# A change to a kernel

A Trainium2 kernel in Tile for eight cores. Each change is traced through the code before it is run; then its result is given, and at the end why.

## The inputs

From the reference program:

~~~python
kernel_name = 'mk_decoder_preln_d1_seqx_r8_658dee'
~~~

The reference program's inputs, by name, type and shape, before any split over the cores:

~~~text
x: bfloat16 [2, 512, 128]
ctx_768: bfloat16 [2, 32, 96]
L0_attn_W_attn: bfloat16 [128, 384]
L0_attn_b_attn: bfloat16 [384]
L0_attn_W_proj: bfloat16 [128, 128]
L0_attn_b_proj: bfloat16 [128]
L0_xattn_Wq: bfloat16 [128, 1024]
L0_xattn_Wk: bfloat16 [96, 1024]
L0_xattn_Wv: bfloat16 [96, 1024]
L0_xattn_Wo: bfloat16 [1024, 128]
L0_xattn_bo: bfloat16 [128]
L0_ffn_router_w: bfloat16 [8, 128]
L0_ffn_gate_w: bfloat16 [8, 352, 128]
L0_ffn_up_w: bfloat16 [8, 352, 128]
L0_ffn_down_w: bfloat16 [8, 128, 352]
~~~

## The kernel

This version passes the check below.

~~~python
import math
from concourse import mybir
import concourse.bass as bass
F32 = mybir.dt.float32
F32R = mybir.dt.float32r
F16 = mybir.dt.float16
BF = mybir.dt.bfloat16
U32 = mybir.dt.uint32
ACT = mybir.ActivationFunctionType
ALU = mybir.AluOpType
AX = mybir.AxisListType
EPS = 1e-5
RS8 = 8.0 ** -0.5
def input_shard_spec():
    eight = ("core_a", "core_b", "hbm")
    four = ("core_b", "hbm")
    return {
        "x": ("core_a", None, None),
        "ctx_768": ("core_a", None, None),
        "L0_xattn_Wq": (None, four),
        "L0_xattn_Wk": (None, four),
        "L0_xattn_Wv": (None, four),
        "L0_xattn_Wo": (four, None),
        "L0_ffn_gate_w": (eight, None, None),
        "L0_ffn_up_w": (eight, None, None),
        "L0_ffn_down_w": (eight, None, None),
    }
def kernel(tc, ins, outs):
    nc = tc.nc
    E = mybir.EngineType
    with tc.sbuf_pool(name="sb", bufs=1) as sb, tc.psum_pool(name="psM", bufs=3) as psM, \
            tc.psum_pool(name="psW", bufs=1) as psW:
        with tc.manual_schedule(engines={E.PE, E.DVE, E.Activation, E.Pool, E.SP}):
            body(tc, nc, ins, outs[0], sb, psM, psW)
def body(tc, nc, ins, out, sb, psM, psW):
    V, S, G, T = nc.vector, nc.scalar, nc.gpsimd, nc.tensor
    D = nc.sync
    x = ins["x"][0]
    groups = [list(range(8))]
    WT = 1088
    AB = 272
    def t(name, shape, dt):
        return sb.tile(shape, dt, name=name)
    def pm(shape, dt, name):
        return psM.tile(shape, dt, name=name, tag="m")
    wqkv = t("wqkv", [128, 384], BF)
    D.dma_start(out=wqkv[:], in_=ins["L0_attn_W_attn"][:, :])
    xk = t("xk", [128, 4, 128], BF)
    for a in range(2):
        D.dma_start(out=xk[:, 2 * a:2 * a + 2, :],
                    in_=x[256 * a:256 * a + 256, :].rearrange("(k p) d -> p k d", k=2))
    pid_a = S.partition_id()
    xo = t("xo", [128, 1, 128], BF)
    S.dma_start(out=xo[:], in_=x.rearrange("(p j) d -> p j d", j=4)[:, bass.ds(pid_a % 4, 1), :])
    S.preload_act_table_set("natural_log_exp_and_others")
    brow = t("brow", [1, 640], BF)
    D.dma_start(out=brow[:, 0:384], in_=ins["L0_attn_b_attn"][None, :])
    ctx = t("ctx", [32, 96], BF)
    D.dma_start(out=ctx[:], in_=ins["ctx_768"][0])
    rw = t("rw", [8, 128], BF)
    D.dma_start(out=rw[:], in_=ins["L0_ffn_router_w"][:, :])
    cwq = t("cwq", [128, 256], BF)
    D.dma_start(out=cwq[:], in_=ins["L0_xattn_Wq"][:, :])
    gn = t("gn", [88, 4, 128], BF)
    un = t("un", [88, 4, 128], BF)
    dn = t("dn", [128, 352], BF)
    D.dma_start(out=gn[:], in_=ins["L0_ffn_gate_w"][0].rearrange("(c p) h -> p c h", c=4))
    D.dma_start(out=un[:], in_=ins["L0_ffn_up_w"][0].rearrange("(c p) h -> p c h", c=4))
    cwk = t("cwk", [96, 256], BF)
    D.dma_start(out=cwk[:], in_=ins["L0_xattn_Wk"][:, :])
    cwv = t("cwv", [96, 256], BF)
    D.dma_start(out=cwv[:], in_=ins["L0_xattn_Wv"][:, :])
    cwo = t("cwo", [128, 2, 128], BF)
    D.dma_start(out=cwo[:], in_=ins["L0_xattn_Wo"].rearrange("(c p) f -> p c f", c=2))
    D.dma_start(out=dn[:], in_=ins["L0_ffn_down_w"][0])
    wp = t("wp", [128, 128], BF)
    D.dma_start(out=wp[:], in_=ins["L0_attn_W_proj"][:, :])
    D.dma_start(out=brow[:, 384:512], in_=ins["L0_attn_b_proj"][None, :])
    D.dma_start(out=brow[:, 512:640], in_=ins["L0_xattn_bo"][None, :])
    bq, bv, bp, bo = brow[:, 0:128], brow[:, 256:384], brow[:, 384:512], brow[:, 512:640]
    idf = t("idf", [128, 128], F32)
    G.memset(idf[:], 0.0)
    G.affine_select(out=idf[:], in_=idf[:], compare_op=ALU.not_equal, fill=1.0, base=0,
                    pattern=[[-1, 128]], channel_multiplier=1)
    m3 = t("m3", [128, 4, 4], F32)
    G.memset(m3[:], 1.0)
    G.affine_select(out=m3[:], in_=m3[:], compare_op=ALU.is_ge, fill=0.0, base=0,
                    pattern=[[-8, 4], [-32, 4]], channel_multiplier=1)
    G.affine_select(out=m3[:], in_=m3[:], compare_op=ALU.is_ge, fill=0.0, base=7,
                    pattern=[[8, 4], [32, 4]], channel_multiplier=-1)
    mall = t("mall", [128, 4, 32], BF)
    G.memset(mall[:], 1.0)
    G.affine_select(out=mall[:], in_=mall[:], compare_op=ALU.is_ge, fill=0.0, base=0,
                    pattern=[[1, 4], [4, 32]], channel_multiplier=-1)
    iot = t("iot", [128, 8], F32)
    G.iota(iot[:], pattern=[[1, 8]], base=0, channel_multiplier=0, allow_small_or_imprecise_dtypes=True)
    kvd = t("kvd", [128, 4, 64], F16)
    G.memset(kvd[:], 0.0)
    wt = t("wt", [128, WT], BF)
    G.memset(wt[96:128, 960:1088], 0.0)
    pid_g = G.partition_id()
    mj = t("mj", [128, 1, 32], BF)
    G.tensor_copy(mj[:], mall[:, bass.ds(pid_g % 4, 1), :])
    zb = t("zb", [128, 512], BF)
    V.memset(zb[:], 0.0)
    cst = t("cst", [128, 2], F32)
    V.memset(cst[:, 0:1], EPS)
    V.memset(cst[:, 1:2], math.log(RS8))
    eps, lrs = cst[:, 0:1], cst[:, 1:2]
    onesr = t("onesr", [1, 128], BF)
    V.memset(onesr[:], 1.0)
    idb = t("idb", [128, 128], BF)
    idh = t("idh", [128, 128], F16)
    idr = t("idr", [128, 128], F32R)
    cm = t("cm", [128, 128], BF)
    V.tensor_copy(idb[:], idf[:])
    V.tensor_scalar(out=cm[:], in0=idf[:], scalar1=-1.0 / 128, scalar2=None, op0=ALU.add)
    P = [t(f"P{kb}", [128, 16, 128], BF) for kb in range(4)]
    V.memset(P[1][:, :, 0:32], 0.0)
    msk = t("msk", [128, 4], F32)
    V.tensor_reduce(out=msk[:], in_=m3[:], op=ALU.add, axis=AX.X)
    V.tensor_copy(idr[:], idf[:])
    V.tensor_copy(idh[:], idf[:])
    vh = t("vh", [128, 4, 16, 9], F16)
    V.memset(vh[:, :, :, 8:9], 1.0)
    G.memset(P[2][:, :, 0:64], 0.0)
    G.memset(P[3][:, :, 0:96], 0.0)
    wb = psW.tile([128, 512], F32, name="wb")
    def warm(n):
        for _ in range(n):
            T.matmul(wb[:], lhsT=zb[:, 0:128], rhs=zb[:], start=True, stop=True)
    st = t("st", [128, 5, 6], F32)
    mv = t("mv", [128, 5, 2], F32)
    lnv = t("lnv", [128, 5], F32)
    rsq = t("rsq", [128, 1], F32)
    rk8 = t("rk8", [128, 4], F32)
    rk = t("rk", [128, 4], F32)
    xT = t("xT", [128, 512], F32R)
    xoT = t("xoT", [128, 128], F32R)
    wc = t("wc", [128, 384], F32R)
    kT = t("kT", [128, 512], F32R)
    qr = t("qr", [128, 128], F32R)
    qz = t("qz", [128, 4, 128], F32R)
    pw0 = pm([128, 256], F32, "pw0")
    pw1 = pm([128, 128], F32, "pw1")
    pxo = pm([128, 128], BF, "pxo")
    with tc.psum_pool(name="psE", bufs=4) as psE:
        def pe(shape, dt, name):
            return psE.tile(shape, dt, name=name, tag="e")
        warm(4)
        T.matmul(pw0[:], lhsT=cm[:], rhs=wqkv[:, 128:384], start=True, stop=True)
        T.matmul(pw1[:], lhsT=cm[:], rhs=wqkv[:, 0:128], start=True, stop=True)
        V.tensor_copy(wc[:, 128:256], pw0[:, 0:128])
        pxt = [pe([128, 2, 128], BF, f"pxt{a}") for a in range(2)]
        for a in range(2):
            for b in range(2):
                T.transpose(pxt[a][:, b, :], xk[:, 2 * a + b, :], idb[:])
        T.transpose(pxo[:], xo[:, 0, :], idb[:])
        S.copy(xT[:, 0:256], pxt[0][:].rearrange("p a b -> p (a b)"))
        S.copy(wc[:, 0:128], pw1[:])
        S.copy(xT[:, 256:512], pxt[1][:].rearrange("p a b -> p (a b)"))
        S.copy(xoT[:], pxo[:])
        V.bn_stats(st[:, 0, :], xk[:, 0, :])
        V.bn_stats(st[:, 1, :], xk[:, 1, :])
        V.bn_stats(st[:, 4, :], xo[:, 0, :])
        V.bn_stats(st[:, 2, :], xk[:, 2, :])
        V.bn_aggr(mv[:, 4, :], st[:, 4, :])
        V.bn_stats(st[:, 3, :], xk[:, 3, :])
        S.activation(out=lnv[:, 4:5], in_=mv[:, 4, 1:2], func=ACT.Ln, bias=eps)
        S.activation(out=rsq[:], in_=lnv[:, 4:5], func=ACT.Exp, scale=-0.5)
        for kb in range(4):
            V.bn_aggr(mv[:, kb, :], st[:, kb, :])
        pk = [pe([128, 256], F32, f"pk{a}") for a in range(2)]
        T.matmul(pk[0][:], lhsT=wc[:, 128:256], rhs=xT[:, 0:256], start=True, stop=True)
        pqr = pm([128, 128], F32, "pqr")
        T.matmul(pk[1][:], lhsT=wc[:, 128:256], rhs=xT[:, 256:512], start=True, stop=True)
        T.matmul(pqr[:], lhsT=xoT[:], rhs=wc[:, 0:128], start=True, stop=True)
        S.copy(kT[:, 0:256], pk[0][:])
        V.tensor_scalar(out=qr[:], in0=pqr[:], scalar1=rsq[:], scalar2=None, op0=ALU.mult)
        pq = [pe([128, 1, 128], F32, f"pq{a}") for a in range(2)]
        for a in range(2):
            T.matmul(pq[a][:, 0, :], lhsT=bq, rhs=onesr[:], start=True, stop=False)
        for a in range(2):
            T.matmul(pq[a][:, 0, :], lhsT=qr[:], rhs=idr[:], start=False, stop=True)
        S.activation(out=lnv[:, 0:4], in_=mv[:, 0:4, 1], func=ACT.Ln, bias=eps)
        S.activation(out=rk8[:], in_=lnv[:, 0:4], func=ACT.Exp, scale=-0.5, bias=lrs)
        V.tensor_tensor(out=qz[:, 0:2, :], in0=pq[0][:].to_broadcast([128, 2, 128]),
                        in1=msk[:, 0:2].rearrange("p (c o) -> p c o", o=1).to_broadcast([128, 2, 128]), op=ALU.mult)
        for c in (2, 3):
            S.activation(out=qz[:, c, :], in_=pq[1][:, 0, :], func=ACT.Copy, scale=msk[:, c:c + 1])
        V.tensor_copy(kT[:, 256:512], pk[1][:])
        S.activation(out=rk[:], in_=lnv[:, 0:4], func=ACT.Exp, scale=-0.5)
        V.tensor_copy(wc[:, 256:384], pw0[:, 128:256])
    ctT = t("ctT", [96, 32], BF)
    cqt = t("cqt", [128, 2, 128], F16)
    rwt = t("rwt", [128, 8], BF)
    rc = t("rc", [128, 8], F32)
    bT = t("bT", [128, 128], F32)
    ab = t("ab", [128, AB], F16)
    bvc = t("bvc", [128, 1], BF)
    boc = t("boc", [128, 1], F32)
    aba = t("aba", [128, 8, AB], F16)
    abo = t("abo", [128, 4, AB], F16)
    wta = t("wta", [128, 8, WT], BF)
    every = t("every", [128, 8, 128], BF)
    def acc(o, lhsT, rhs, start=False):
        T.matmul(o, lhsT=lhsT, rhs=rhs, start=start, stop=False, skip_group_check=True)
    def scores(kb, a):
        nq = 128 - 32 * kb
        ss = psS.tile([128, 2, 512], F32, name=f"ss{kb}{a}", tag="S")
        for r in range(2):
            rr = slice(64 * a + 32 * r, 64 * a + 32 * r + 32)
            T.matmul(ss[:, r, 0:4 * nq], lhsT=kT[rr, 128 * kb:128 * kb + 128], rhs=qz[rr, :, 32 * kb:128],
                     start=True, stop=True)
        S.activation(out=P[kb][:, 8 * a:8 * a + 8, 32 * kb:128].rearrange("p (r c) q -> p r c q", r=2),
                     in_=ss[:, :, 0:4 * nq].rearrange("p r (c q) -> p r c q", c=4), func=ACT.Exp,
                     scale=rk8[:, kb:kb + 1])
    def diag(kb, a, E):
        dg = P[kb][:, 8 * a:8 * a + 8, 32 * kb:32 * kb + 32]
        E.tensor_tensor(out=dg, in0=dg, in1=mj[:].to_broadcast([128, 8, 32]), op=ALU.mult)
    def av(kb, a, first, last):
        for h in range(8 * a, 8 * a + 8):
            T.matmul(pav[:, h, :], lhsT=P[kb][:, h, :], rhs=vh[:, kb, h, :],
                     start=first and h == 0, stop=last, skip_group_check=True)
    seq = [(kb, a) for kb in (1, 0, 2, 3) for a in range(2)]
    with tc.psum_pool(name="psS", bufs=2) as psS:
        scores(*seq[0])
        diag(*seq[0], G)
        scores(*seq[1])
        diag(*seq[1], G)
        pv = pm([128, 4, 16, 8], F32, "pv")
        for kb in range(4):
            T.matmul(pv[:, kb].rearrange("p h d -> p (h d)"), lhsT=xT[:, 128 * kb:128 * kb + 128],
                     rhs=wc[:, 256:384], start=True, stop=True)
        V.tensor_tensor(out=vh[:, :, :, 0:8], in0=pv[:],
                        in1=rk[:].rearrange("p (k a b) -> p k a b", a=1, b=1).to_broadcast([128, 4, 16, 8]),
                        op=ALU.mult)
        pct = pm([128, 40], BF, "pct")
        T.transpose(pct[0:96, 0:32], ctx[:], idb[0:32, 0:32])
        T.transpose(pct[:, 32:40], rw[:], idb[0:8, 0:8])
        V.tensor_copy(ctT[:], pct[0:96, 0:32])
        V.tensor_copy(rwt[:], pct[:, 32:40])
        scores(*seq[2])
        diag(*seq[2], G)
        pqt = pm([128, 2, 128], F32, "pqt")
        for c in range(2):
            T.matmul(pqt[:, c, :], lhsT=cwq[:, 128 * c:128 * c + 128], rhs=cm[:], start=True, stop=True)
        V.tensor_copy(cqt[:], pqt[:])
        pgu = pm([128, 704], BF, "pgu")
        for c in range(4):
            T.transpose(pgu[:, 88 * c:88 * c + 88], gn[:, c, :], idb[0:88, 0:88])
        for c in range(4):
            T.transpose(pgu[:, 352 + 88 * c:440 + 88 * c], un[:, c, :], idb[0:88, 0:88])
        V.tensor_copy(wt[:, 0:704], pgu[:])
        scores(*seq[3])
        diag(*seq[3], G)
        pav = pm([128, 16, 9], F32, "pav")
        av(*seq[0], True, False)
        pkv = pm([128, 4, 32], F32, "pkv")
        for c in range(2):
            T.matmul(pkv[:, c, :], lhsT=cwk[:, 128 * c:128 * c + 128], rhs=ctT[:], start=True, stop=True)
            T.matmul(pkv[:, 2 + c, :], lhsT=cwv[:, 128 * c:128 * c + 128], rhs=ctT[:], start=True, stop=True)
        V.tensor_copy(kvd[0:64, :, 0:32], pkv[0:64, :, :])
        V.tensor_copy(kvd[64:128, :, 32:64], pkv[64:128, :, :])
        scores(*seq[4])
        av(*seq[1], False, False)
        diag(*seq[4], V)
        pab = pm([128, 3, 128], F32, "pab")
        for c in range(2):
            T.matmul(pab[:, 2, 64 * c:64 * c + 64], lhsT=cwo[:, c, :], rhs=kvd[:, 2 + c, :], start=True, stop=True)
        for c in range(2):
            T.matmul(pab[:, 0, 64 * c:64 * c + 64], lhsT=cqt[:, c, :], rhs=kvd[:, c, :], start=True, stop=True)
        for c in range(2):
            T.matmul(pab[64 * c:64 * c + 64, 1, :], lhsT=kvd[:, 2 + c, :], rhs=cwo[:, c, :], start=True, stop=True)
        V.tensor_copy(bT[:], pab[:, 2, :])
        V.tensor_scalar(out=ab[:, 0:128], in0=pab[:, 0, :], scalar1=0.125, scalar2=None, op0=ALU.mult)
        V.tensor_copy(ab[:, 128:256], pab[:, 1, :])
        pcol = pm([128, 10], F32, "pcol")
        T.matmul(pcol[:, 0:8], lhsT=cm[:], rhs=rwt[:], start=True, stop=True)
        T.matmul(pcol[:, 8:9], lhsT=bv, rhs=onesr[:, 0:1], start=True, stop=True)
        T.matmul(pcol[:, 9:10], lhsT=bo, rhs=onesr[:, 0:1], start=True, stop=True)
        V.tensor_copy(rc[:], pcol[:, 0:8])
        scores(*seq[5])
        diag(*seq[5], V)
        V.tensor_copy(bvc[:], pcol[:, 8:9])
        V.tensor_copy(boc[:], pcol[:, 9:10])
        bvb = bvc[:].to_broadcast([128, 128])
        av(*seq[2], False, False)
        pbr = pm([128, 8], F32, "pbr")
        T.matmul(pbr[:], lhsT=bT[:], rhs=rc[:], start=True, stop=True)
        V.tensor_copy(ab[:, 256:264], pbr[:])
        V.tensor_tensor(out=ab[:, 264:272], in0=pbr[:], in1=ab[:, 256:264], op=ALU.subtract)
        scores(*seq[6])
        pdn = pm([128, 3, 128], BF, "pdn")
        for c, n in ((0, 128), (1, 128), (2, 96)):
            T.transpose(pdn[0:n, c, :], dn[:, 128 * c:128 * c + n], idb[:])
        V.tensor_copy(wt[:, 704:960], pdn[:, 0:2, :].rearrange("p a b -> p (a b)"))
        V.tensor_copy(wt[0:96, 960:1088], pdn[0:96, 2, :])
        diag(*seq[6], V)
        scores(*seq[7])
        diag(*seq[7], V)
        av(*seq[3], False, False)
        av(*seq[4], False, False)
        av(*seq[5], False, False)
    with tc.collective(replica_groups=groups, shared_outs=[aba[:], wta[:], every[:]], sems=3) as cc, \
            tc.psum_pool(name="psT", bufs=4) as psT:
        s0, s1, s2 = cc.sems
        cc.remote_dma_broadcast_einops(aba[:], ab[:], remote_sem=s0, repeat="R p f -> S p R f")
        cc.remote_dma_broadcast_einops(wta[:], wt[:], remote_sem=s1, repeat="R p f -> S p R f")
        cc.wait_inc(s0, 16, acquire=[aba[:]])
        cc.wait_inc(s1, 16, acquire=[wta[:]])
        G.tensor_copy(abo[:], aba[:, bass.ds((pid_g // 4) * 4, 4), :])
        def pT(shape, dt, name):
            return psT.tile(shape, dt, name=name, tag="t")
        px = pm([128, 128], F32, "px")
        pxT = pm([128, 128], F32, "pxT")
        acc(px[:], onesr[:], bp, True)
        acc(px[:], bvb, wp[:])
        acc(px[:], idb[:], xo[:, 0, :])
        acc(pxT[:], bp, onesr[:], True)
        acc(pxT[:], wp[:], bvb)
        acc(pxT[:], xo[:, 0, :], idb[:])
        av(*seq[6], False, True)
        av(*seq[7], False, True)
        rl = t("rl", [128, 16, 1], F32)
        V.reciprocal(rl[:], pav[:, :, 8:9])
        af = t("af", [128, 16, 8], F16)
        V.tensor_tensor(out=af[:], in0=pav[:, :, 0:8], in1=rl[:].to_broadcast([128, 16, 8]), op=ALU.mult)
        pat = pT([128, 128], F16, "pat")
        T.transpose(pat[:], af[:].rearrange("p h d -> p (h d)"), idh[:])
        aT = t("aT", [128, 128], F16)
        V.tensor_copy(aT[:], pat[:])
        acc(px[:], aT[:], wp[:])
        acc(pxT[:], wp[:], aT[:])
        def stats(n):
            s6 = t(f"s6{n}", [128, 6], F32)
            m2 = t(f"m2{n}", [128, 2], F32)
            V.bn_stats(s6[:], px[:])
            V.bn_aggr(m2[:], s6[:])
            return m2
        def rstd(n, m2):
            l = t(f"l{n}", [128, 1], F32)
            r = t(f"r{n}", [128, 1], F32)
            S.activation(out=l[:], in_=m2[:, 1:2], func=ACT.Ln, bias=eps)
            S.activation(out=r[:], in_=l[:], func=ACT.Exp, scale=-0.5)
            return r
        x1t = t("x1t", [128, 128], F16)
        S.copy(x1t[:], pxT[:])
        rs2 = rstd(2, stats(2))
        psc = [pT([128, 256], F32, f"psc{a}") for a in range(2)]
        for a in range(2):
            T.matmul(psc[a][:], lhsT=x1t[:], rhs=abo[:, 2 * a:2 * a + 2, 0:128], start=True, stop=True)
        x1f = t("x1f", [128, 128], F32)
        V.tensor_scalar(out=x1f[:], in0=pxT[:], scalar1=boc[:], scalar2=None, op0=ALU.add)
        plg = pm([128, 8], F32, "plg")
        acc(plg[:], x1f[:], rc[:], True)
        acc(px[:], onesr[:], bo)
        acc(pxT[:], bo, onesr[:])
        warm(3)
        cp = t("cp", [128, 16, 32], F32)
        cs = t("cs", [128, 16, 1], F32)
        cr = t("cr", [128, 16, 1], F32)
        cpn = t("cpn", [128, 16, 32], F16)
        for a in range(2):
            hh_ = slice(8 * a, 8 * a + 8)
            S.activation(out=cp[:, hh_, :], in_=psc[a][:].rearrange("p (h k) -> p h k", k=32), func=ACT.Exp,
                         scale=rs2[:])
            V.tensor_reduce(out=cs[:, hh_, :], in_=cp[:, hh_, :], op=ALU.add, axis=AX.X)
            V.reciprocal(cr[:, hh_, :], cs[:, hh_, :])
            (G if a == 0 else V).tensor_tensor(out=cpn[:, hh_, :], in0=cp[:, hh_, :],
                                               in1=cr[:, hh_, :].to_broadcast([128, 8, 32]), op=ALU.mult)
        pt = t("pt", [128, 4, 128], F16)
        for a in range(2):
            ppt = pT([128, 2, 128], F16, f"ppt{a}")
            for c in range(2):
                T.transpose(ppt[:, c, :], cpn[:, 8 * a + 4 * c:8 * a + 4 * c + 4, :].rearrange("p h k -> p (h k)"),
                            idh[:])
            if a == 0:
                S.copy(pt[:, 0:2, :], ppt[:])
            else:
                V.tensor_copy(pt[:, 2:4, :], ppt[:])
        for cs_ in ((0, 1), (2, 3)):
            for c in cs_:
                acc(plg[:], pt[:, c, :], abo[:, c, 256:264])
                acc(plg[:], pt[:, c, :], abo[:, c, 264:272])
            for c in cs_:
                acc(px[:], pt[:, c, :], abo[:, c, 128:256])
            for c in cs_:
                acc(pxT[:], abo[:, c, 128:256], pt[:, c, :])
        warm(3)
        mx8 = t("mx8", [128, 8], F32)
        ix8 = t("ix8", [128, 8], U32)
        ixf = t("ixf", [128, 1], F32)
        mnr = t("mnr", [128, 1], F16)
        em = t("em", [128, 8], F32)
        emr = t("emr", [128, 8], F16)
        x3 = t("x3", [128, 1, 128], F16)
        V.max(mx8[:], plg[:])
        m3s = stats(3)
        V.tensor_scalar(out=mnr[:], in0=m3s[:, 0:1], scalar1=-1.0, scalar2=None, op0=ALU.mult)
        rs3 = rstd(3, m3s)
        V.max_index(ix8[:], mx8[:], plg[:])
        acc(pxT[:], mnr[:].to_broadcast([128, 128]), idh[:])
        S.copy(x3[:, 0, :], pxT[:])
        V.tensor_copy(ixf[:], ix8[:, 0:1])
        V.tensor_scalar(out=emr[:], in0=iot[:], scalar1=ixf[:], scalar2=rs3[:], op0=ALU.is_equal, op1=ALU.mult)
        V.tensor_scalar(out=em[:], in0=iot[:], scalar1=ixf[:], scalar2=None, op0=ALU.is_equal)
        xe = t("xe", [128, 8, 128], F16)
        pmk = [pT([128, n, 128], F32, f"pmk{i}") for i, n in enumerate((2, 2, 4))]
        for i, e0 in enumerate((0, 2, 4)):
            for e in range(e0, (2, 4, 8)[i]):
                T.matmul(pmk[i][:, e - e0, :], lhsT=emr[:, e:e + 1].to_broadcast([128, 128]), rhs=idh[:],
                         start=True, stop=True)
        mks = t("mks", [128, 4, 128], F16)
        S.copy(mks[:], pmk[2][:])
        S.preload_act_table(ACT.Silu)
        for a in range(2):
            V.tensor_tensor(out=xe[:, 2 * a:2 * a + 2, :], in0=pmk[a][:],
                            in1=x3[:].to_broadcast([128, 2, 128]), op=ALU.mult)
        V.tensor_tensor(out=xe[:, 4:8, :], in0=mks[:], in1=x3[:].to_broadcast([128, 4, 128]), op=ALU.mult)
        pg = pm([128, 3, 128], F32, "pg")
        pu = pm([128, 3, 128], F32, "pu")
        for e in range(8):
            for k, pp in ((0, pg), (1, pu)):
                for c in range(3):
                    o = 352 * k + 128 * c
                    T.matmul(pp[:, c, :], lhsT=wta[:, e, o:o + 128], rhs=xe[:, e, :],
                             start=(e == 0 and c == 0), stop=(e == 7), skip_group_check=True)
        hs = t("hs", [128, 3, 128], F32)
        hh = t("hh", [128, 3, 128], BF)
        for c in range(3):
            S.activation(out=hs[:, c, :], in_=pg[:, c, :], func=ACT.Silu)
            V.tensor_tensor(out=hh[:, c, :], in0=pu[:, c, :], in1=hs[:, c, :], op=ALU.mult)
        py = [pT([128, n, 128], F32, f"py{i}") for i, n in enumerate((4, 2, 2))]
        for i, (e, n) in enumerate(((0, 4), (4, 2), (6, 2))):
            for c in range(3):
                T.matmul(py[i][:], lhsT=hh[:, c, :], rhs=wta[:, e:e + n, 704 + 128 * c:832 + 128 * c],
                         start=c == 0, stop=c == 2)
        ym = t("ym", [128, 8, 128], BF)
        emb = em[:].rearrange("p (e o) -> p e o", o=1)
        V.tensor_tensor(out=ym[:, 0:4, :], in0=py[0][:], in1=emb[:, 0:4, :].to_broadcast([128, 4, 128]), op=ALU.mult)
        for e in (4, 5):
            S.activation(out=ym[:, e, :], in_=py[1][:, e - 4, :], func=ACT.Copy, scale=em[:, e:e + 1])
        V.tensor_tensor(out=ym[:, 6:8, :], in0=py[2][:], in1=emb[:, 6:8, :].to_broadcast([128, 2, 128]), op=ALU.mult)
        for e in range(8):
            T.matmul(px[:], lhsT=idb[:], rhs=ym[:, e, :], start=False, stop=e == 7, skip_group_check=True)
        mine = t("mine", [128, 128], BF)
        V.tensor_copy(mine[:], px[:])
        cc.remote_dma_broadcast_einops(every[:], mine[:], remote_sem=s2, repeat="R p f -> S p R f")
        cc.wait_inc(s2, 16, acquire=[every[:]])
    D.dma_start(out=out.rearrange("b (p r) f -> p b (r f)", r=4),
                in_=every[:].rearrange("p (b r) f -> p b (r f)", b=2))
~~~

## The check

Each version is built for the chip and then run in the instruction-level simulator with its race detector on. The run must end, and the outputs must be finite and agree with the reference within bounds. A version can fail by a data race, a semaphore race, a deadlock, NaN or inf, wrong values, a read of memory that it has not written, or a refusal by the build. The simulator fills memory that was never written with NaN and refuses most reads of bytes that still belong to an earlier tile. Tile gives a tile its slot at its first write; tiles of one tag take their slots in the order in which the code first writes them, while other ready work may be reordered; a deadlock over slots is found when the kernel is built.

## Change 1, to the kernel above

~~~diff
--- before.py
+++ after.py
@@ -46,32 +46,31 @@
     wqkv = t("wqkv", [128, 384], BF)
     D.dma_start(out=wqkv[:], in_=ins["L0_attn_W_attn"][:, :])
     xk = t("xk", [128, 4, 128], BF)
-    for a in range(2):
-        D.dma_start(out=xk[:, 2 * a:2 * a + 2, :],
-                    in_=x[256 * a:256 * a + 256, :].rearrange("(k p) d -> p k d", k=2))
+    D.dma_start(out=xk[:, 0:2, :], in_=x[0:256, :].rearrange("(k p) d -> p k d", k=2))
     pid_a = S.partition_id()
     xo = t("xo", [128, 1, 128], BF)
     S.dma_start(out=xo[:], in_=x.rearrange("(p j) d -> p j d", j=4)[:, bass.ds(pid_a % 4, 1), :])
+    S.dma_start(out=xk[:, 2:4, :], in_=x[256:512, :].rearrange("(k p) d -> p k d", k=2))
     S.preload_act_table_set("natural_log_exp_and_others")
+    ctx = t("ctx", [32, 96], BF)
+    D.dma_start(out=ctx[:], in_=ins["ctx_768"][0])
     brow = t("brow", [1, 640], BF)
     D.dma_start(out=brow[:, 0:384], in_=ins["L0_attn_b_attn"][None, :])
-    ctx = t("ctx", [32, 96], BF)
-    D.dma_start(out=ctx[:], in_=ins["ctx_768"][0])
     rw = t("rw", [8, 128], BF)
     D.dma_start(out=rw[:], in_=ins["L0_ffn_router_w"][:, :])
     cwq = t("cwq", [128, 256], BF)
     D.dma_start(out=cwq[:], in_=ins["L0_xattn_Wq"][:, :])
-    gn = t("gn", [88, 4, 128], BF)
-    un = t("un", [88, 4, 128], BF)
-    dn = t("dn", [128, 352], BF)
-    D.dma_start(out=gn[:], in_=ins["L0_ffn_gate_w"][0].rearrange("(c p) h -> p c h", c=4))
-    D.dma_start(out=un[:], in_=ins["L0_ffn_up_w"][0].rearrange("(c p) h -> p c h", c=4))
     cwk = t("cwk", [96, 256], BF)
     D.dma_start(out=cwk[:], in_=ins["L0_xattn_Wk"][:, :])
     cwv = t("cwv", [96, 256], BF)
     D.dma_start(out=cwv[:], in_=ins["L0_xattn_Wv"][:, :])
     cwo = t("cwo", [128, 2, 128], BF)
     D.dma_start(out=cwo[:], in_=ins["L0_xattn_Wo"].rearrange("(c p) f -> p c f", c=2))
+    gn = t("gn", [88, 4, 128], BF)
+    un = t("un", [88, 4, 128], BF)
+    dn = t("dn", [128, 352], BF)
+    D.dma_start(out=gn[:], in_=ins["L0_ffn_gate_w"][0].rearrange("(c p) h -> p c h", c=4))
+    D.dma_start(out=un[:], in_=ins["L0_ffn_up_w"][0].rearrange("(c p) h -> p c h", c=4))
     D.dma_start(out=dn[:], in_=ins["L0_ffn_down_w"][0])
     wp = t("wp", [128, 128], BF)
     D.dma_start(out=wp[:], in_=ins["L0_attn_W_proj"][:, :])
@@ -125,10 +124,10 @@
     V.memset(vh[:, :, :, 8:9], 1.0)
     G.memset(P[2][:, :, 0:64], 0.0)
     G.memset(P[3][:, :, 0:96], 0.0)
-    wb = psW.tile([128, 512], F32, name="wb")
-    def warm(n):
+    wb = psW.tile([128, 512], F32, name="wb", tag="wb")
+    def warm(n, w=512):
         for _ in range(n):
-            T.matmul(wb[:], lhsT=zb[:, 0:128], rhs=zb[:], start=True, stop=True)
+            T.matmul(wb[:, 0:w], lhsT=zb[:, 0:128], rhs=zb[:, 0:w], start=True, stop=True)
     st = t("st", [128, 5, 6], F32)
     mv = t("mv", [128, 5, 2], F32)
     lnv = t("lnv", [128, 5], F32)
@@ -151,45 +150,48 @@
         T.matmul(pw0[:], lhsT=cm[:], rhs=wqkv[:, 128:384], start=True, stop=True)
         T.matmul(pw1[:], lhsT=cm[:], rhs=wqkv[:, 0:128], start=True, stop=True)
         V.tensor_copy(wc[:, 128:256], pw0[:, 0:128])
+        V.tensor_copy(wc[:, 0:128], pw1[:])
         pxt = [pe([128, 2, 128], BF, f"pxt{a}") for a in range(2)]
-        for a in range(2):
-            for b in range(2):
-                T.transpose(pxt[a][:, b, :], xk[:, 2 * a + b, :], idb[:])
+        warm(1, 128)
+        for b in range(2):
+            T.transpose(pxt[0][:, b, :], xk[:, b, :], idb[:])
         T.transpose(pxo[:], xo[:, 0, :], idb[:])
         S.copy(xT[:, 0:256], pxt[0][:].rearrange("p a b -> p (a b)"))
-        S.copy(wc[:, 0:128], pw1[:])
-        S.copy(xT[:, 256:512], pxt[1][:].rearrange("p a b -> p (a b)"))
         S.copy(xoT[:], pxo[:])
+        warm(1, 256)
+        V.bn_stats(st[:, 4, :], xo[:, 0, :])
         V.bn_stats(st[:, 0, :], xk[:, 0, :])
+        V.bn_aggr(mv[:, 4, :], st[:, 4, :])
         V.bn_stats(st[:, 1, :], xk[:, 1, :])
-        V.bn_stats(st[:, 4, :], xo[:, 0, :])
         V.bn_stats(st[:, 2, :], xk[:, 2, :])
-        V.bn_aggr(mv[:, 4, :], st[:, 4, :])
         V.bn_stats(st[:, 3, :], xk[:, 3, :])
         S.activation(out=lnv[:, 4:5], in_=mv[:, 4, 1:2], func=ACT.Ln, bias=eps)
         S.activation(out=rsq[:], in_=lnv[:, 4:5], func=ACT.Exp, scale=-0.5)
-        for kb in range(4):
-            V.bn_aggr(mv[:, kb, :], st[:, kb, :])
         pk = [pe([128, 256], F32, f"pk{a}") for a in range(2)]
         T.matmul(pk[0][:], lhsT=wc[:, 128:256], rhs=xT[:, 0:256], start=True, stop=True)
         pqr = pm([128, 128], F32, "pqr")
-        T.matmul(pk[1][:], lhsT=wc[:, 128:256], rhs=xT[:, 256:512], start=True, stop=True)
         T.matmul(pqr[:], lhsT=xoT[:], rhs=wc[:, 0:128], start=True, stop=True)
+        for b in range(2):
+            T.transpose(pxt[1][:, b, :], xk[:, 2 + b, :], idb[:])
         S.copy(kT[:, 0:256], pk[0][:])
+        S.copy(xT[:, 256:512], pxt[1][:].rearrange("p a b -> p (a b)"))
         V.tensor_scalar(out=qr[:], in0=pqr[:], scalar1=rsq[:], scalar2=None, op0=ALU.mult)
         pq = [pe([128, 1, 128], F32, f"pq{a}") for a in range(2)]
         for a in range(2):
             T.matmul(pq[a][:, 0, :], lhsT=bq, rhs=onesr[:], start=True, stop=False)
+        warm(1)
         for a in range(2):
             T.matmul(pq[a][:, 0, :], lhsT=qr[:], rhs=idr[:], start=False, stop=True)
+        T.matmul(pk[1][:], lhsT=wc[:, 128:256], rhs=xT[:, 256:512], start=True, stop=True)
+        for kb in range(4):
+            V.bn_aggr(mv[:, kb, :], st[:, kb, :])
         S.activation(out=lnv[:, 0:4], in_=mv[:, 0:4, 1], func=ACT.Ln, bias=eps)
+        V.tensor_tensor(out=qz[:, 0:3, :], in0=pq[0][:].to_broadcast([128, 3, 128]),
+                        in1=msk[:, 0:3].rearrange("p (c o) -> p c o", o=1).to_broadcast([128, 3, 128]), op=ALU.mult)
+        S.activation(out=qz[:, 3, :], in_=pq[1][:, 0, :], func=ACT.Copy, scale=msk[:, 3:4])
         S.activation(out=rk8[:], in_=lnv[:, 0:4], func=ACT.Exp, scale=-0.5, bias=lrs)
-        V.tensor_tensor(out=qz[:, 0:2, :], in0=pq[0][:].to_broadcast([128, 2, 128]),
-                        in1=msk[:, 0:2].rearrange("p (c o) -> p c o", o=1).to_broadcast([128, 2, 128]), op=ALU.mult)
-        for c in (2, 3):
-            S.activation(out=qz[:, c, :], in_=pq[1][:, 0, :], func=ACT.Copy, scale=msk[:, c:c + 1])
+        S.activation(out=rk[:], in_=lnv[:, 0:4], func=ACT.Exp, scale=-0.5)
         V.tensor_copy(kT[:, 256:512], pk[1][:])
-        S.activation(out=rk[:], in_=lnv[:, 0:4], func=ACT.Exp, scale=-0.5)
         V.tensor_copy(wc[:, 256:384], pw0[:, 128:256])
     ctT = t("ctT", [96, 32], BF)
     cqt = t("cqt", [128, 2, 128], F16)
@@ -223,11 +225,16 @@
             T.matmul(pav[:, h, :], lhsT=P[kb][:, h, :], rhs=vh[:, kb, h, :],
                      start=first and h == 0, stop=last, skip_group_check=True)
     seq = [(kb, a) for kb in (1, 0, 2, 3) for a in range(2)]
-    with tc.psum_pool(name="psS", bufs=2) as psS:
+    with tc.psum_pool(name="psS", bufs=2, reuse_waits="tile") as psS:
         scores(*seq[0])
         diag(*seq[0], G)
         scores(*seq[1])
         diag(*seq[1], G)
+        pct = pm([128, 40], BF, "pct")
+        T.transpose(pct[0:96, 0:32], ctx[:], idb[0:32, 0:32])
+        T.transpose(pct[:, 32:40], rw[:], idb[0:8, 0:8])
+        V.tensor_copy(ctT[:], pct[0:96, 0:32])
+        V.tensor_copy(rwt[:], pct[:, 32:40])
         pv = pm([128, 4, 16, 8], F32, "pv")
         for kb in range(4):
             T.matmul(pv[:, kb].rearrange("p h d -> p (h d)"), lhsT=xT[:, 128 * kb:128 * kb + 128],
@@ -235,36 +242,23 @@
         V.tensor_tensor(out=vh[:, :, :, 0:8], in0=pv[:],
                         in1=rk[:].rearrange("p (k a b) -> p k a b", a=1, b=1).to_broadcast([128, 4, 16, 8]),
                         op=ALU.mult)
-        pct = pm([128, 40], BF, "pct")
-        T.transpose(pct[0:96, 0:32], ctx[:], idb[0:32, 0:32])
-        T.transpose(pct[:, 32:40], rw[:], idb[0:8, 0:8])
-        V.tensor_copy(ctT[:], pct[0:96, 0:32])
-        V.tensor_copy(rwt[:], pct[:, 32:40])
-        scores(*seq[2])
-        diag(*seq[2], G)
         pqt = pm([128, 2, 128], F32, "pqt")
         for c in range(2):
             T.matmul(pqt[:, c, :], lhsT=cwq[:, 128 * c:128 * c + 128], rhs=cm[:], start=True, stop=True)
         V.tensor_copy(cqt[:], pqt[:])
-        pgu = pm([128, 704], BF, "pgu")
-        for c in range(4):
-            T.transpose(pgu[:, 88 * c:88 * c + 88], gn[:, c, :], idb[0:88, 0:88])
-        for c in range(4):
-            T.transpose(pgu[:, 352 + 88 * c:440 + 88 * c], un[:, c, :], idb[0:88, 0:88])
-        V.tensor_copy(wt[:, 0:704], pgu[:])
-        scores(*seq[3])
-        diag(*seq[3], G)
-        pav = pm([128, 16, 9], F32, "pav")
-        av(*seq[0], True, False)
+        scores(*seq[2])
+        diag(*seq[2], G)
         pkv = pm([128, 4, 32], F32, "pkv")
         for c in range(2):
             T.matmul(pkv[:, c, :], lhsT=cwk[:, 128 * c:128 * c + 128], rhs=ctT[:], start=True, stop=True)
             T.matmul(pkv[:, 2 + c, :], lhsT=cwv[:, 128 * c:128 * c + 128], rhs=ctT[:], start=True, stop=True)
         V.tensor_copy(kvd[0:64, :, 0:32], pkv[0:64, :, :])
         V.tensor_copy(kvd[64:128, :, 32:64], pkv[64:128, :, :])
-        scores(*seq[4])
-        av(*seq[1], False, False)
-        diag(*seq[4], V)
+        warm(1)
+        scores(*seq[3])
+        diag(*seq[3], G)
+        pav = pm([128, 16, 9], F32, "pav")
+        av(*seq[0], True, False)
         pab = pm([128, 3, 128], F32, "pab")
         for c in range(2):
             T.matmul(pab[:, 2, 64 * c:64 * c + 64], lhsT=cwo[:, c, :], rhs=kvd[:, 2 + c, :], start=True, stop=True)
@@ -280,30 +274,41 @@
         T.matmul(pcol[:, 8:9], lhsT=bv, rhs=onesr[:, 0:1], start=True, stop=True)
         T.matmul(pcol[:, 9:10], lhsT=bo, rhs=onesr[:, 0:1], start=True, stop=True)
         V.tensor_copy(rc[:], pcol[:, 0:8])
-        scores(*seq[5])
-        diag(*seq[5], V)
         V.tensor_copy(bvc[:], pcol[:, 8:9])
         V.tensor_copy(boc[:], pcol[:, 9:10])
         bvb = bvc[:].to_broadcast([128, 128])
-        av(*seq[2], False, False)
+        scores(*seq[4])
+        av(*seq[1], False, False)
         pbr = pm([128, 8], F32, "pbr")
         T.matmul(pbr[:], lhsT=bT[:], rhs=rc[:], start=True, stop=True)
         V.tensor_copy(ab[:, 256:264], pbr[:])
         V.tensor_tensor(out=ab[:, 264:272], in0=pbr[:], in1=ab[:, 256:264], op=ALU.subtract)
+        diag(*seq[4], V)
+        scores(*seq[5])
+        diag(*seq[5], V)
+        av(*seq[2], False, False)
+        pgu = pm([128, 704], BF, "pgu")
+        for c in range(4):
+            T.transpose(pgu[:, 88 * c:88 * c + 88], gn[:, c, :], idb[0:88, 0:88])
+        for c in range(4):
+            T.transpose(pgu[:, 352 + 88 * c:440 + 88 * c], un[:, c, :], idb[0:88, 0:88])
+        V.tensor_copy(wt[:, 0:704], pgu[:])
         scores(*seq[6])
+        av(*seq[3], False, False)
         pdn = pm([128, 3, 128], BF, "pdn")
         for c, n in ((0, 128), (1, 128), (2, 96)):
             T.transpose(pdn[0:n, c, :], dn[:, 128 * c:128 * c + n], idb[:])
+        diag(*seq[6], V)
         V.tensor_copy(wt[:, 704:960], pdn[:, 0:2, :].rearrange("p a b -> p (a b)"))
         V.tensor_copy(wt[0:96, 960:1088], pdn[0:96, 2, :])
-        diag(*seq[6], V)
         scores(*seq[7])
         diag(*seq[7], V)
-        av(*seq[3], False, False)
         av(*seq[4], False, False)
         av(*seq[5], False, False)
+        av(*seq[6], False, True)
+        av(*seq[7], False, True)
     with tc.collective(replica_groups=groups, shared_outs=[aba[:], wta[:], every[:]], sems=3) as cc, \
-            tc.psum_pool(name="psT", bufs=4) as psT:
+            tc.psum_pool(name="psT", bufs=4, reuse_waits="tile") as psT:
         s0, s1, s2 = cc.sems
         cc.remote_dma_broadcast_einops(aba[:], ab[:], remote_sem=s0, repeat="R p f -> S p R f")
         cc.remote_dma_broadcast_einops(wta[:], wt[:], remote_sem=s1, repeat="R p f -> S p R f")
@@ -320,8 +325,6 @@
         acc(pxT[:], bp, onesr[:], True)
         acc(pxT[:], wp[:], bvb)
         acc(pxT[:], xo[:, 0, :], idb[:])
-        av(*seq[6], False, True)
-        av(*seq[7], False, True)
         rl = t("rl", [128, 16, 1], F32)
         V.reciprocal(rl[:], pav[:, :, 8:9])
         af = t("af", [128, 16, 8], F16)
@@ -361,14 +364,17 @@
         cs = t("cs", [128, 16, 1], F32)
         cr = t("cr", [128, 16, 1], F32)
         cpn = t("cpn", [128, 16, 32], F16)
-        for a in range(2):
-            hh_ = slice(8 * a, 8 * a + 8)
-            S.activation(out=cp[:, hh_, :], in_=psc[a][:].rearrange("p (h k) -> p h k", k=32), func=ACT.Exp,
+        hv = [slice(0, 8), slice(8, 16)]
+        for a in range(2):
+            S.activation(out=cp[:, hv[a], :], in_=psc[a][:].rearrange("p (h k) -> p h k", k=32), func=ACT.Exp,
                          scale=rs2[:])
-            V.tensor_reduce(out=cs[:, hh_, :], in_=cp[:, hh_, :], op=ALU.add, axis=AX.X)
-            V.reciprocal(cr[:, hh_, :], cs[:, hh_, :])
-            (G if a == 0 else V).tensor_tensor(out=cpn[:, hh_, :], in0=cp[:, hh_, :],
-                                               in1=cr[:, hh_, :].to_broadcast([128, 8, 32]), op=ALU.mult)
+        for a in range(2):
+            V.tensor_reduce(out=cs[:, hv[a], :], in_=cp[:, hv[a], :], op=ALU.add, axis=AX.X)
+        for a in range(2):
+            V.reciprocal(cr[:, hv[a], :], cs[:, hv[a], :])
+        for a in range(2):
+            V.tensor_tensor(out=cpn[:, hv[a], :], in0=cp[:, hv[a], :], in1=cr[:, hv[a], :].to_broadcast([128, 8, 32]),
+                            op=ALU.mult)
         pt = t("pt", [128, 4, 128], F16)
         for a in range(2):
             ppt = pT([128, 2, 128], F16, f"ppt{a}")
@@ -396,13 +402,13 @@
         emr = t("emr", [128, 8], F16)
         x3 = t("x3", [128, 1, 128], F16)
         V.max(mx8[:], plg[:])
+        V.max_index(ix8[:], mx8[:], plg[:])
         m3s = stats(3)
+        V.tensor_copy(ixf[:], ix8[:, 0:1])
         V.tensor_scalar(out=mnr[:], in0=m3s[:, 0:1], scalar1=-1.0, scalar2=None, op0=ALU.mult)
         rs3 = rstd(3, m3s)
-        V.max_index(ix8[:], mx8[:], plg[:])
         acc(pxT[:], mnr[:].to_broadcast([128, 128]), idh[:])
         S.copy(x3[:, 0, :], pxT[:])
-        V.tensor_copy(ixf[:], ix8[:, 0:1])
         V.tensor_scalar(out=emr[:], in0=iot[:], scalar1=ixf[:], scalar2=rs3[:], op0=ALU.is_equal, op1=ALU.mult)
         V.tensor_scalar(out=em[:], in0=iot[:], scalar1=ixf[:], scalar2=None, op0=ALU.is_equal)
         xe = t("xe", [128, 8, 128], F16)
@@ -419,31 +425,38 @@
                             in1=x3[:].to_broadcast([128, 2, 128]), op=ALU.mult)
         V.tensor_tensor(out=xe[:, 4:8, :], in0=mks[:], in1=x3[:].to_broadcast([128, 4, 128]), op=ALU.mult)
         pg = pm([128, 3, 128], F32, "pg")
-        pu = pm([128, 3, 128], F32, "pu")
-        for e in range(8):
-            for k, pp in ((0, pg), (1, pu)):
-                for c in range(3):
-                    o = 352 * k + 128 * c
-                    T.matmul(pp[:, c, :], lhsT=wta[:, e, o:o + 128], rhs=xe[:, e, :],
-                             start=(e == 0 and c == 0), stop=(e == 7), skip_group_check=True)
+        pu = [psW.tile([128, 512], F32, name="pu0", tag="wb"), pm([128, 512], F32, "pu1"), pT([128, 512], F32, "pu2")]
+        py = [pT([128, n, 128], F32, f"py{i}") for i, n in enumerate((4, 3, 1))]
         hs = t("hs", [128, 3, 128], F32)
         hh = t("hh", [128, 3, 128], BF)
+        def up(c):
+            for e in range(8):
+                T.matmul(pu[c][:, 0:128], lhsT=wta[:, e, 352 + 128 * c:480 + 128 * c], rhs=xe[:, e, :],
+                         start=e == 0, stop=e == 7)
+        def down(c):
+            for i, (e, n) in enumerate(((0, 4), (4, 3), (7, 1))):
+                T.matmul(py[i][:], lhsT=hh[:, c, :], rhs=wta[:, e:e + n, 704 + 128 * c:832 + 128 * c],
+                         start=c == 0, stop=c == 2)
+        for e in range(8):
+            for c in range(3):
+                T.matmul(pg[:, c, :], lhsT=wta[:, e, 128 * c:128 * c + 128], rhs=xe[:, e, :],
+                         start=(e == 0 and c == 0), stop=(e == 7), skip_group_check=True)
         for c in range(3):
             S.activation(out=hs[:, c, :], in_=pg[:, c, :], func=ACT.Silu)
-            V.tensor_tensor(out=hh[:, c, :], in0=pu[:, c, :], in1=hs[:, c, :], op=ALU.mult)
-        py = [pT([128, n, 128], F32, f"py{i}") for i, n in enumerate((4, 2, 2))]
-        for i, (e, n) in enumerate(((0, 4), (4, 2), (6, 2))):
-            for c in range(3):
-                T.matmul(py[i][:], lhsT=hh[:, c, :], rhs=wta[:, e:e + n, 704 + 128 * c:832 + 128 * c],
-                         start=c == 0, stop=c == 2)
+        for c in range(3):
+            up(c)
+            V.tensor_tensor(out=hh[:, c, :], in0=pu[c][:, 0:128], in1=hs[:, c, :], op=ALU.mult)
+            if c:
+                down(c - 1)
+        down(2)
         ym = t("ym", [128, 8, 128], BF)
         emb = em[:].rearrange("p (e o) -> p e o", o=1)
         V.tensor_tensor(out=ym[:, 0:4, :], in0=py[0][:], in1=emb[:, 0:4, :].to_broadcast([128, 4, 128]), op=ALU.mult)
-        for e in (4, 5):
+        for e in (4, 5, 6):
             S.activation(out=ym[:, e, :], in_=py[1][:, e - 4, :], func=ACT.Copy, scale=em[:, e:e + 1])
-        V.tensor_tensor(out=ym[:, 6:8, :], in0=py[2][:], in1=emb[:, 6:8, :].to_broadcast([128, 2, 128]), op=ALU.mult)
-        for e in range(8):
-            T.matmul(px[:], lhsT=idb[:], rhs=ym[:, e, :], start=False, stop=e == 7, skip_group_check=True)
+        V.tensor_scalar(out=ym[:, 7, :], in0=py[2][:, 0, :], scalar1=em[:, 7:8], scalar2=None, op0=ALU.mult)
+        for e in (4, 0, 1, 2, 3, 5, 7, 6):
+            T.matmul(px[:], lhsT=idb[:], rhs=ym[:, e, :], start=False, stop=e == 6, skip_group_check=True)
         mine = t("mine", [128, 128], BF)
         V.tensor_copy(mine[:], px[:])
         cc.remote_dma_broadcast_einops(every[:], mine[:], remote_sem=s2, repeat="R p f -> S p R f")
~~~

### Trace

1. Hunks in order.
- Loads: the second half of `xk` moves to the ACT queue; `ctx`, `cwk`, `cwv`, `cwo` go ahead of `gn`, `un`.
- `wb` gets tag "wb"; `warm` gets a width.
- Prologue: `wc[:, 0:128]` is copied by `V`; `pxt[1]`, `pk[1]` and the `bn_aggr` loop move later; `qz[:, 0:3]` is done by `V`, `qz[:, 3]` by `S`.
- `psS` and `psT` get `reuse_waits="tile"`; the attention fillers are reordered; `av` of seq 6 and 7 moves in front of the collective.
- Cross-attention softmax: split into loops, all multiplies on `V`.
- Router: `max_index` and `ixf` move earlier.
- FFN: `pu` becomes three banks (tag "wb", psM, psT); `py` is split 4/3/1; `up`/`down` interleave; the final sum is reordered.

2. Loads. Can `xk[:, 2:4, :]` be read before it lands? Its readers are `V.bn_stats(st[:, 2, :], ...)`, the one for 3, and the `pxt[1]` transposes. All follow the load in the code, so Tile records a dependency on that DMA. The two halves are disjoint: k 0:2 and 2:4, rows 0:256 and 256:512. Every moved load still precedes its reader.

3. psE, four slots. First writes now run `pxt0`, `pk0`, `pxt1`, `pq0`, `pq1`, `pk1`; the order of the `tile()` calls does not count. Four fill the pool. `pq1` needs `pxt0` released, which `S.copy(xT[:, 0:256], ...)` does, queued before anything that depends on `pq1`. `pk1` needs another release: `pk0` by `S.copy(kT[:, 0:256], pk[0][:])`, or `pxt1` by the next copy. Neither copy waits on `pq` or `pk1`, so there is no cycle.

4. psM in the prologue. `pw0`, `pw1`, `pxo` hold three slots, and `pw0` stays live until `V.tensor_copy(wc[:, 256:384], pw0[:, 128:256])`, behind `qr`. Could `pqr` be stuck behind `pw0`? Slots come from a free pool, and `pw1` is freed by `V.tensor_copy(wc[:, 0:128], pw1[:])`, `pxo` by `S.copy(xoT[:], pxo[:])`. Both precede the `pqr` matmul's needs.

5. Prologue queues. PE: `pk0`, `pqr`, `pxt1`, two bias matmuls, warm, two `qr` matmuls, `pk1`. DVE: the bn work, `qr`, the `bn_aggr` loop, `qz`, `kT`, `wc`. ACT: `xT`, `xoT`, Ln/Exp for `rsq`, `kT`, `xT`, Ln, `qz[3]`, `rk8`, `rk`. `qr` needs `pqr` and `rsq`; `rsq` needs `mv[:, 4]`, made earlier on DVE. Ln over `mv[:, 0:4, 1]` needs the aggregates, which come after `qr` on DVE, and `qr` does not need that Ln. Nothing points backward.

6. `qz` values. `pq[0]` and `pq[1]` both hold q plus the bias, so c = 2 may read `pq[0]`. `[128, 1, 128]` broadcasts to `[128, 3, 128]`, and `msk[:, 0:3]` matches. DVE has one PSUM tensor input (`msk` is in SBUF), inside the limit of one that the Trainium skill states for VectorE. DVE reads `pq0`, ACT reads `pq1`: separate banks. The open `pq` groups also lie in separate banks, so neither start clears the other's bits.

7. Attention slots. psM first writes: `pct`, `pv`, `pqt`, `pkv`, `pav`, `pab`, `pcol`, `pbr`, `pgu`, `pdn`, `px`, `pxT`. From `pav` on, two slots rotate. `pbr` needs `pab` free, done by the `bT` and `ab` copies; `pgu` needs `pcol`, freed by the `boc` copy, or `pbr`, freed by the subtraction. `px` and `pxT` need `pdn` and `pgu` freed, by the `wt` copies. At that point `pav`, `px`, `pxT` are exactly three.

8. Do new reads precede their writes? `pct` fills `ctT` before `pkv` reads it; `cqt` and `kvd` precede `pab`; `rwt` precedes `pcol`; `bT` and `rc` precede `pbr`; `bvc` precedes `bvb`. `pbr` sits behind `av(*seq[1])` on PE, which needs the Pool diag of seq 1 and `vh`; DVE made `vh` earlier. `diag(*seq[4], V)` then waits only for the exp. `av(*seq[3])` needs a Pool diag queued long before. `av` of 4 to 7 follow their DVE diags.

9. `pav` accumulation. Only seq 0 with h = 0 has start, still first. Seq 1 h = 8..15 finds clear bits and overwrites; seq 2 adds. Seq 6 and 7 stay last, and all eight pairs run once. `V.reciprocal(rl[:], ...)` comes after them.

10. `reuse_waits="tile"`. Whether this weakens a wait rests on builder code not printed. Among the printed accesses that need ordering are slot reuse in `psS` (matmul after exp) and the pools' handover of banks. Nothing printed shows a wait dropped; this stays an open risk.

11. Softmax. `cp`, `cs`, `cr`, `cpn` halves are written before they are read, in disjoint slices. The Pool multiply removed had no other consumer than the transposes, which now depend on DVE.

12. Router. `V.max`, `V.max_index` are now adjacent: a same-engine read after write on `mx8`. The Trainium skill warns that the DRAIN alone does not make that safe. Tile tracks the dependency on `mx8` and generates the semaphores, and the same holds for `ix8` into `ixf`. `plg` is complete before both.

13. FFN slots. `pg` and `pu1` need two psM slots beside `px`: `plg` is freed by `max_index`, `pxT` by `S.copy(x3[:, 0, :], pxT[:])`, both upstream of `xe`. `pu0` takes the slot of `wb`, whose only accessors are warm matmuls on PE; no `warm` follows. psT first writes: `py0`, `py1`, `py2` (in `down(0)`, at c = 1), then `pu2` at c = 2. That is four live in four slots; `pmk` tiles were released by the `xe` multiplies and `mks`. Does `pu2` need `py` to end? No: a fourth slot is free.

14. FFN order. c = 0: `up(0)`, `hh[0]`. c = 1: `up(1)`, `hh[1]`, `down(0)`. c = 2: `up(2)`, `hh[2]`, `down(1)`; then `down(2)`. `start=c == 0` falls in `down(0)`, stop in `down(2)`, each `py` in its own bank (2048, 1536, 512 bytes). Each `pu` starts at e = 0 in its own bank. Up columns 352+128c reach 736 at c = 2; the extra 32 rows of `hh` meet `wt[96:128, 960:1088]`, still zeroed.

15. Output. `py` covers experts 0..3, 4..6, 7; `ym` writes 0:4, then 4, 5, 6, then 7. The sum order 4,0,1,2,3,5,7,6 covers all eight once, with stop at 6 last, and `px` keeps start False. The collective's three semaphores and waits of 16 are unaltered.

16. No fault was found. The riskiest new access is the reuse of PSUM by `pu0`, `pu1`, `pu2` beside live `py` and `px`; the slot order above and `V.max_index(ix8[:], mx8[:], plg[:])` ahead of it close it. What remains is the unseen effect of `reuse_waits`. The forecast is a pass.

Verdict before the run: it passes the check (chance of passing: 84 in 100).

### Result

The version passed the check.

## Why change 1 passed

A near version read memory that it had not written, or went out of bounds:

~~~text
concourse.bass_interp.WorkerFailure: Worker process crashed during simulation: 1 (exit code 1), 2 (exit code 1), 4 (exit code 1), 5 (exit code 1), 6 (exit code 1), 7 (exit code 1), 8 (exit code 1)
Worker 1 raised RuntimeError: Attempt to read data for psum tensor pu1_577 (id: 43) accessed memory that's potentially conflicting with
- pxT_454 (line 45, id: 31)
(The other workers' errors are in this exception's `raised`, and on stderr.)
~~~

From that version to this one:

~~~diff
--- before.py
+++ after.py
@@ -442,12 +442,11 @@
                 T.matmul(pg[:, c, :], lhsT=wta[:, e, 128 * c:128 * c + 128], rhs=xe[:, e, :],
                          start=(e == 0 and c == 0), stop=(e == 7), skip_group_check=True)
-        up(0)
         for c in range(3):
             S.activation(out=hs[:, c, :], in_=pg[:, c, :], func=ACT.Silu)
+        for c in range(3):
+            up(c)
             V.tensor_tensor(out=hh[:, c, :], in0=pu[c][:, 0:128], in1=hs[:, c, :], op=ALU.mult)
-        up(1)
-        down(0)
-        up(2)
-        down(1)
+            if c:
+                down(c - 1)
         down(2)
         ym = t("ym", [128, 8, 128], BF)
~~~

It holds because each `pu[c]` is written before it is read. The weak spot is the new FFN loop: `up(c)` comes directly before `V.tensor_tensor(out=hh[:, c, :], in0=pu[c][:, 0:128], ...)`, and its eight matmuls write `pu[c][:, 0:128]`, starting at e = 0.

In the near version only `up(0)` stood ahead of the loop, and the multiply sat in the loop with the Silu. At c = 1 it read `pu[1]`, while `up(1)` came after the loop. Tile gives a slot at the first write, and that read, ahead of it in the code, had no producer to depend on. The message fits: the read of `pu1_577` met memory that may still be `pxT_454`'s, an earlier tile of the same psM pool. `pu[2]` was also read ahead of `up(2)`, but the message names only `pu1`.

The deciding rule, slot at first write and refusal of an earlier tile's bytes, comes from the stated check and the message; the write order comes from the code. In this version `pg` and `pu1` can take the slots of `plg` and `pxT`, whose last readers, `V.max_index(...)` and `S.copy(x3[:, 0, :], pxT[:])`, feed `xe`. `pu2` finds the fourth psT slot beside three `py` tiles. The chip was not run.

The trace in hindsight. The forecast was right. Step 14 decided it with "c = 1: `up(1)`, `hh[1]`, `down(0)`", the order that the near version broke, though it never put this as write before read of `pu[c]`; step 13 supplied the slots.

Step 16 is incomplete, not false, where it says `V.max_index(...)` "ahead of it close it": that line frees `plg`. The message puts `pu1` over `pxT`, released by `S.copy(x3[:, 0, :], pxT[:])`, as step 13 had it, and `up(c)` is what puts the write first. Step 1 slips on one load: `ctx` already stood ahead of `gn` and `un`, and the diff moves it ahead of `brow`; nothing in the verdict rests on that.

The counts recompute: 2048, 1536 and 512 bytes, column 736, four psT tiles. Step 10 left `reuse_waits="tile"` to builder code not printed; the pass settles it for this version in the simulator only.

To carry over. When producers and consumers of several PSUM tiles are interleaved by hand, check for each index that the matmuls writing the tile stand in the code before its first read. A tile() call alone gives no slot and no dependency.
